# A change to a kernel

A Trainium2 kernel in raw Bass. Each change is traced through the code before it is run; then its result is given, and at the end why.

## The inputs

From the reference program:

~~~python
kernel_name = 'mk_sandwich_d1_jaxref_r8_db61d0'
~~~

The reference program's inputs, by name, type and shape:

~~~text
L0_attn_x: float32 [16, 256, 128]
L0_attn_ln1_g: float32 [2, 128]
L0_attn_ln1_b: float32 [2, 128]
L0_attn_wq: float32 [2, 128, 128]
L0_attn_bq: float32 [2, 128]
L0_attn_wk: float32 [2, 128, 128]
L0_attn_bk: float32 [2, 128]
L0_attn_wv: float32 [2, 128, 128]
L0_attn_bv: float32 [2, 128]
L0_attn_wo: float32 [2, 128, 128]
L0_attn_bo: float32 [2, 128]
L0_attn_ln2_g: float32 [2, 128]
L0_attn_ln2_b: float32 [2, 128]
L0_attn_w1: float32 [2, 128, 512]
L0_attn_b1: float32 [2, 512]
L0_attn_w2: float32 [2, 512, 128]
L0_attn_b2: float32 [2, 128]
L0_attn_lnf_g: float32 [128]
L0_attn_lnf_b: float32 [128]
L0_ffn_w_router: float32 [128, 32]
L0_ffn_w_gate: float32 [32, 128, 128]
L0_ffn_w_up: float32 [32, 128, 128]
L0_ffn_w_down: float32 [32, 128, 128]
~~~

## The kernel

This version passes the check below. Parts that the changes do not touch are left out, as marked.

~~~python
from contextlib import ExitStack
import numpy as np
import concourse.bass as bass
from concourse import mybir
F32 = mybir.dt.float32
BF16 = mybir.dt.bfloat16
U32 = mybir.dt.uint32
ALU = mybir.AluOpType
ACT = mybir.ActivationFunctionType
AX = mybir.AxisListType
P = 128
NB, T = 16, 256
H, HD = 16, 8
L = 2
FF = 512
NCH = FF // P
E, CAP = 32, 160
NT = NB * T // P
HALF = CAP // 2
# ... lines 20 to 24 left out
ROW_PROD = 64
ROW_ALL = 112
ROW_MAX = 113
# ... lines 28 to 34 stand in the diff
    krows = np.zeros((P, T), np.float32)
    for j in range(N_MASK):
        qrows[ROW_MASK + j, [3 * j, P + 1 + 3 * j]] = 1.0
        krows[ROW_MASK + j] = np.where(q < P, np.where(q > 3 * j, BIG, 0.0), np.where(q > P + 1 + 3 * j, BIG, 0.0))
    qrows[ROW_ALL] = (q % 3 == 0) & (q < P)
    krows[ROW_ALL] = np.where(q >= P, BIG, 0.0)
    krows[ROW_MAX:ROW_MAX + 3] = 1.0
# ... lines 42 to 49 stand in the diff
def item_at(n):
    if n < 0 or n > 2 * NB + 3 or n in (1, 3, 2 * NB, 2 * NB + 2):
# ... lines 52 to 54 left out
class Step:
    def __init__(self, s=None, i=None, c=0):
        def at(d):
            if i is None:
                return item_at(s + d)
# ... lines 60 to 73 stand in the diff
        _build(nc, ctx, ins, out)
def _build(nc, ctx, ins, out):
    def sb(name, shape, dt=F32):
        return ctx.enter_context(nc.sbuf_tensor(name, shape, dt))
# ... lines 78 to 80 left out
    def sem(name):
        if name not in sems:
            sems[name] = ctx.enter_context(nc.semaphore(name))
        return sems[name]
    def due(value):
        return not isinstance(value, int) or value > 0
    def hold(eng, value):
        if value is not None and not isinstance(value, int):
            if eng is nc.vector:
# ... lines 90 to 96 stand in the diff
    XR = sb("x_inner", [P, NT * P])
    qst = [sb(f"q_stack{p}", [P, H, T], BF16) for p in range(2)]
    kst = [sb(f"k_stack{p}", [P, H, T], BF16) for p in range(2)]
    vpad = [sb(f"v_pad{p}", [P, 2, H, 32]) for p in range(2)]
    probs = sb("probs", [P, 8, 2 * T])
    hn = sb("hn", [P, 2, P])
    hT = sb("hT", [P, T])
    qk32 = sb("qk32", [P, 2 * T])
    rest = sb("rest", [P, 2 * T])
    parts = sb("parts", [P, 3, 2 * T], BF16)
# ... lines 107 to 110 left out
    yraw = sb("yraw", [P, 2 * T])
    rden = sb("rden", [P, 2 * H])
    yn = sb("yn", [P, 2 * H, HD])
    yT = sb("yT", [P, T])
# ... lines 115 to 120 stand in the diff
    rs = {k: sb(f"rs_{k}", [P, 2, 2]) for k in bn}
    consts = {k: sb(f"c_{k}", [P, v.shape[1]]) for k, v in constants().items()}
    ident = consts["ident"]
# ... lines 124 to 127 left out
    wq = [sb(f"wq{l}", [P, P]) for l in range(L)]
    wk = [sb(f"wk{l}", [P, P]) for l in range(L)]
    wv = [sb(f"wv{l}", [P, P]) for l in range(L)]
# ... lines 131 to 137 stand in the diff
    wr = sb("wr", [P, E])
    zero = sb("zero", [P, 512])
    scratch = sb("scratch", [P, 5])
    wgate = sb("wgate", [P, E, P])
    wup = sb("wup", [P, E, P])
    wdown = sb("wdown", [P, E, P])
    logits = sb("logits", [P, NT * E])
    slot_in = sb("slot_in", [P, NT], U32)
# ... lines 146 to 161 left out
    sm_ps = [ps(f"sm_ps{i}", [P, 2, T]) for i in range(2)]
    pv_ps = ps("pv_ps", [P, 2 * T])
    mt_ps = ps("mt_ps", [P, 2, 512], BF16)
    ma_ps = ps("ma_ps", [P, 512])
    mb_ps = ps("mb_ps", [P, 512])
    block = ctx.enter_context(nc.Block())
    def x_of(buf, b):
        if isinstance(b, int):
            return buf[:, b * 2 * P:(b + 1) * 2 * P]
        return buf[:, bass.ds(b * (2 * P), 2 * P)]
    def tiles(ap):
        return ap.rearrange("p (t c) -> p t c", t=2)
    def tile_of(buf, b, t):
        if isinstance(b, int):
# ... lines 176 to 189 stand in the diff
        buf = (qst[0], qst[1], kst[0], kst[1])[q]
        return buf[0:HALF, :, :].rearrange("p h t -> p (h t)").bitcast(F32).rearrange("p (n c) -> p n c", c=P)
    def sync_tail(sp):
        sp.wait_ge(sem("scattered"), 16 * NT)
        for q in range(4):
            rows = xbuf_d[q * 8 * CAP:(q + 1) * 8 * CAP, :].rearrange("(n p) c -> p n c", p=HALF)
            sp.dma_start(expert_rows(q), rows).then_inc(sem(f"buf_in{q}"), 16)
        for e in range(E):
            sp.wait_ge(sem("y_out"), e + 1)
            rows = ybuf_d[e * CAP:(e + 1) * CAP, :].rearrange("(n p) c -> p n c", p=HALF)
# ... lines 200 to 209 left out
        pool.wait_ge(sem("xt"), NB)
# ... lines 211 to 273 left out
        link(dve.tensor_reduce(small["rev"][:, :], cd, AX.X, ALU.max))
        dve.tensor_tensor(oh, cd, wide(small["rev"][:, :]), ALU.is_equal).then_inc(sem("onehot"), 1)
# ... lines 276 to 279 left out
        for m, bank in enumerate((ma_ps, mb_ps)):
# ... lines 281 to 287 left out
        for m, bank in enumerate(sm_ps):
# ... lines 289 to 300 left out
        link(dve.tensor_tensor(small["to"][:, :], small["slot"][:, :], consts["dump"][:, :], ALU.subtract))
        link(dve.tensor_tensor(small["to"][:, :], small["to"][:, :], small["taken"][:, :], ALU.mult))
        link(dve.tensor_tensor(slot_in[:, :], small["to"][:, :], consts["dump"][:, :], ALU.add))
# ... lines 304 to 340 left out
        pe.wait_ge(sem("xt"), NB)
        pe.wait_ge(sem("exp"), 16 * 2 * NB)
        pe.wait_ge(sem("maxed"), 16 * 2 * NB)
        pe.wait_ge(sem("ffn_out"), 2 * NB)
# ... lines 345 to 355 left out
                pe.wait_ge(sem("gelu"), 4 * 2 * NB)
# ... lines 357 to 367 left out
        for m, bank in enumerate((ma_ps, mb_ps)):
# ... lines 369 to 402 left out
    def _(sp):
        xv = ins["L0_attn_x"].rearrange("b (t p) c -> p (b t) c", p=P)
        xo = XO[:, :].rearrange("p (n c) -> p n c", c=P)
        sp.dma_start(xo[:, 0:2, :], xv[:, 0:2, :]).then_inc(sem("x_first"), 16)
# ... lines 407 to 438 stand in the diff
            sp.dma_start(w[:, :, :], ins["L0_ffn_w_" + name].rearrange("e h f -> h e f")).then_inc(sem("experts_in"), 16)
        sp.wait_ge(sem("zeroed"), 1)
# ... lines 441 to 443 left out
        sp.dma_start(ybuf_d[DUMP:DUMP + P, :], zero[:, 0:P]).then_inc(sem("dram_zero"), 16)
# ... lines 445 to 460 stand in the diff
                         nm_rows[:, g, :]).then_inc(sem(f"max_in{g}"), 16)
        def step(w, _):
            if w.next is not None:
                read_stack(w.next, 1)
            if w.cur is not None:
                max_rows(w.cur, 1)
# ... lines 467 to 479 stand in the diff
                read_stack(w.proj, 0)
        run_steps(sp, step)
        sync_tail(sp)
    @block.gpsimd
    def _(pool):
# ... lines 485 to 495 left out
        pool.wait_ge(sem("scratch"), 1)
        def rstd(key, o, count):
            pool.wait_ge(sem(f"mv_{key}"), count)
            pool.tensor_tensor(rs[key][:, :, 0:1], mv[key][:, :, 1:2], eps_mh[:, :, 0:1], ALU.add).then_inc(sem(f"ve_{key}"), 1)
            pool.wait_ge(sem(f"ve_{key}"), o + 1)
            pool.tensor_tensor(rs[key][:, :, 1:2], rs[key][:, :, 0:1], eps_mh[:, :, 1:2], ALU.pow).then_inc(sem(f"rs_{key}"), 1)
        def normalize(key, o, count, dst, src, done):
            rstd(key, o, count)
            pool.tensor_tensor(dst, src, mv[key][:, :, 0:1].to_broadcast([P, 2, P]), ALU.subtract).then_inc(sem(f"sub_{key}"), 1)
            pool.wait_ge(sem(f"sub_{key}"), o + 1)
            pool.wait_ge(sem(f"rs_{key}"), o + 1)
# ... lines 507 to 521 stand in the diff
                pool.wait_ge(sem("f1_norm"), f + 1)
                pool.tensor_tensor(fin[:, :, :], fin[:, :, :], lnf[:, 0:1, :].to_broadcast([P, 2, P]), ALU.mult).then_inc(sem("f1_g"), 1)
                pool.wait_ge(sem("f1_g"), f + 1)
                pool.tensor_tensor(fin[:, :, :], fin[:, :, :], lnf[:, 1:2, :].to_broadcast([P, 2, P]), ALU.add).then_inc(sem("f1_b"), 1)
            if w.proj is not None:
                o = w.proj.o
                pool.wait_ge(sem("qk32"), o + 1)
# ... lines 529 to 535 stand in the diff
                normalize("f2", f, 2 * f + 2, fin[:, :, :], fin[:, :, :], "f2_norm")
# ... lines 537 to 554 stand in the diff
    def _(dve):
        dve.wait_ge(sem("setup_in"), 16 * N_LOADS)
        dve.tensor_copy(identb[:, :], ident[:, :]).then_inc(sem("dve_const"), 1)
        dve.tensor_copy(trib[:, :], consts["tri"][:, :]).then_inc(sem("dve_const"), 1)
        dve.memset(onesb[:, :], 1.0).then_inc(sem("dve_const"), 1)
        dve.memset(scratch[:, :], 0.0).then_inc(sem("scratch"), 1)
# ... lines 561 to 567 stand in the diff
                    last = dve.tensor_copy(buf[p][0:ROWS, h:h + 4, :],
                                           consts[key][0:ROWS, :].rearrange("p (o t) -> p o t", o=1).to_broadcast([ROWS, 4, T]))
        last.then_inc(sem("stack_const"), 1)
        for l in range(L):
# ... lines 572 to 577 stand in the diff
                src = buf[:, t, :] if b is None else tile_of(buf, b, t)
                dve.bn_stats(bn[key][:, t, :], src).then_inc(sem(f"bn_{key}"), 1)
        def aggregate(key, o):
            dve.wait_ge(sem(f"bn_{key}"), 2 * o + 2)
            hold(dve, o)
            for t in range(2):
                dve.bn_aggr(mv[key][:, t, :], bn[key][:, t, :]).then_inc(sem(f"mv_{key}"), 1)
# ... lines 585 to 587 left out
            dve.wait_ge(sem("maxed"), 16 * item.o + 8 * g + 8)
# ... lines 589 to 599 left out
        def minus_max_rows(item, g):
            c = 2 * item.o + g
            dve.wait_ge(sem("nm_mm"), c + 1)
            if due(16 * item.o):
                dve.wait_ge(sem(f"max_in{g}"), 16 * item.o)
            dve.tensor_copy(nm_rows[:, g, :], mt_ps[0:48, g, 0:P]).then_inc(sem("nm_rows"), 1)
        def step(w, _):
            for j in range(H):
                if w.next is not None:
                    o = w.next.o
                    dve.wait_ge(sem("sm_mm"), 16 * o + j + 1)
# ... lines 611 to 631 stand in the diff
                    src = ma_ps[:, :].rearrange("p (n r) -> p n r", r=32)
                    dve.reciprocal(rden[:, :].rearrange("p (n u) -> p n u", u=2), src[:, :, 16:18]).then_inc(sem("rden"), 1)
                    dve.wait_ge(sem("rden"), a.o + 1)
                    if due(a.o):
                        dve.wait_ge(sem("ynt_mm"), a.o)
                    dve.tensor_tensor(yn[:, :, :].rearrange("p (n u) d -> p n u d", u=2),
# ... lines 638 to 692 stand in the diff
    def _(act):
        def step(w, _):
            for j in range(H):
# ... lines 696 to 707 left out
                    act.activation(yraw[:, :], pv_ps[:, :], ACT.Copy).then_inc(sem("yraw"), 1)
                if j == 1 and w.next is not None:
# ... lines 710 to 714 left out
                    for u in range(2):
                        dst = vpad[c.p][:, :, :, :].rearrange("p t (n u) c -> p t n u c", u=2)[:, :, :, u, 8 * u:8 * u + HD]
# ... lines 717 to 764 stand in the diff
    @block.tensor
    def _(pe):
        pe.wait_ge(sem("setup_in"), 16 * N_LOADS)
# ... lines 768 to 775 stand in the diff
                b = a if masked else 1 - a
                x, y = (kst, qst) if transposed else (qst, kst)
                last = pe.matmul(bank[:, a, b * P:(b + 1) * P], x[item.p][rows, h, a * P:(a + 1) * P],
                                 y[item.p][rows, h, b * P:(b + 1) * P], start=True, stop=True)
            return last
        def weigh(item, q):
            pe.wait_ge(sem("exp"), 16 * item.o + 4 * q + 4)
            if q == 0:
                if due(item.o):
                    pe.wait_ge(sem("yraw"), item.o)
# ... lines 786 to 792 stand in the diff
                                     start=(u == 0 and t == 0), stop=(u == 1 and t == 1),
                                     tile_position=(0, 32 * g), skip_group_check=True)
            last.then_inc(sem("pv_mm"), 1)
        def turn_maxima(item, g):
            c = 2 * item.o + g
            pe.wait_ge(sem("nm_parts"), c + 1)
            if due(c):
# ... lines 800 to 812 stand in the diff
                        pe.wait_ge(sem("v_in"), k.o + 1)
# ... lines 814 to 862 stand in the diff
                        last = pe.transpose(mb_ps[:, t * P:(t + 1) * P], hn[:, t, :], ident[:, :])
# ... lines 864 to 873 stand in the diff
                        last = pe.transpose(ma_ps[:, m * P:(m + 1) * P], yraw[:, n * P:(n + 1) * P], ident[:, :])
                    last.then_inc(sem("yt_mm"), 1)
                if j == 4 and w.proj is not None:
                    c = w.proj
                    pe.wait_ge(sem("hT"), c.o + 1)
                    for side, wt in enumerate((wq, wk)):
                        last = pe.matmul(mb_ps[:, side * T:(side + 1) * T], wt[c.l][:, :], hT[:, :], start=True, stop=True)
# ... lines 881 to 927 stand in the diff
                                 "w1", "b1", "w2", "b2", "lnf_g", "lnf_b")]
# ... lines 929 to 943 left out
~~~

## The check

Each version is built for the chip and then run in the instruction-level simulator with its race detector on. The run must end, and the outputs must be finite and agree with the reference within bounds. A version can fail by a data race, a semaphore race, a deadlock, NaN or inf, wrong values, a read of memory that it has not written, or a refusal by the build. The simulator fills memory that was never written with NaN and refuses most reads of bytes that still belong to an earlier tile.

## Change 1, to the kernel above

~~~diff
--- before.py
+++ after.py
@@ -28,7 +28,7 @@
 ROWS = 116
 BLOCKS = [(0, 0), (0, 1), (0, 2), (1, 0), (1, 1), (2, 0)]
 DUMP = E * CAP
-FIRST_LOOP, LAST_LOOP = 3, 13
+FIRST_LOOP, LAST_LOOP = 4, 13
 def constants():
     q = np.arange(T)
     qrows = np.zeros((P, T), np.float32)
@@ -42,8 +42,10 @@
     ident = np.eye(P, dtype=np.float32)
     tri = np.triu(np.ones((P, P), np.float32))
     rev = np.tile(E - np.arange(E, dtype=np.float32), (P, 1))
+    order = np.arange(P).reshape(2, 2, 4, HD).transpose(0, 2, 1, 3).reshape(-1)
+    perm = np.eye(P, dtype=np.float32)[:, order]
     dump = DUMP + np.arange(NT, dtype=np.float32)[None, :] * P + np.arange(P, dtype=np.float32)[:, None]
-    return {"qrows": qrows, "krows": krows, "ident": ident, "tri": tri, "rev": rev, "dump": dump}
+    return {"qrows": qrows, "krows": krows, "ident": ident, "tri": tri, "rev": rev, "dump": dump, "perm": perm}
 class Item:
     def __init__(self, n, o, b, layer, parity):
         self.n, self.o, self.b, self.l, self.p = n, o, b, layer, parity
@@ -60,14 +62,17 @@
             k = c + d
             b = i + k // 2 if k % 2 == 0 else i + (k - 5) // 2
             return Item(None, 2 * i + (k - 2), b, k % 2, k % 2)
+        self.pre = at(3)
+        self.raw = self.pre if self.pre is not None and self.pre.l == 0 else None
+        self.proj = at(2)
+        self.next = at(1)
         self.cur = at(0)
-        self.next = at(1)
-        self.proj = at(2)
-        raw = at(4)
-        self.raw = raw if raw is not None and raw.l == 0 else None
         self.post = at(-1)
         self.last = at(-2)
-        self.final = self.last if self.last is not None and self.last.l == 1 else None
+        self.old = at(-3)
+        old, oldest = self.old, at(-4)
+        self.final = old if old is not None and old.l == 1 else None
+        self.router = oldest if oldest is not None and oldest.l == 1 else None
 def build(nc, ins, out):
     ctx = ExitStack()
     with ctx:
@@ -90,7 +95,7 @@
                 eng.tensor_copy(scratch[:, 0:1], scratch[:, 1:2])
             else:
                 eng.tensor_tensor(scratch[:, 2:3], scratch[:, 3:4], scratch[:, 4:5], ALU.add)
-    parts_d = [nc.dram_tensor(f"parts_d{p}", (2, 3, HD, H, T), BF16, kind="Internal").ap() for p in range(2)]
+    parts_d = [nc.dram_tensor(f"parts_d{p}", (3, 2, HD, H, T), BF16, kind="Internal").ap() for p in range(2)]
     xbuf_d = nc.dram_tensor("xbuf_d", (DUMP + NB * T, P), F32, kind="Internal").ap()
     ybuf_d = nc.dram_tensor("ybuf_d", (DUMP + P, P), F32, kind="Internal").ap()
     XO = sb("x_outer", [P, NT * P])
@@ -115,6 +120,7 @@
     hn2 = sb("hn2", [P, 2, P])
     h2T = sb("h2T", [P, T])
     gel = sb("gel", [P, NCH, T])
+    w_in = gel[:, :, :].rearrange("p k t -> p (k t)").rearrange("p (n c) -> p n c", c=P)
     fin = sb("fin", [P, 2, P])
     bn = {k: sb(f"bn_{k}", [P, 2, 6]) for k in ("raw", "proj", "post", "f1", "f2", "f3")}
     mv = {k: sb(f"mv_{k}", [P, 2, 2]) for k in bn}
@@ -131,7 +137,7 @@
     wo = [sb(f"wo{l}", [P, P]) for l in range(L)]
     w1 = [sb(f"w1{l}", [P, FF]) for l in range(L)]
     w2 = [sb(f"w2{l}", [P, NCH, P]) for l in range(L)]
-    cols = [sb(f"cols{l}", [P, 7 + NCH]) for l in range(L)]
+    cols = sb("cols", [P, 7 + NCH, L])
     bo_row = [sb(f"bo_row{l}", [P, 2, P]) for l in range(L)]
     b2_row = [sb(f"b2_row{l}", [P, 2, P]) for l in range(L)]
     lnf = sb("lnf", [P, 2, P])
@@ -176,14 +182,14 @@
             return buf[:, (2 * b + t) * P:(2 * b + t + 1) * P]
         return buf[:, bass.ds(b * (2 * P) + t * P, P)]
     def run_steps(eng, step):
-        for s in range(-4, 2 * FIRST_LOOP):
+        for s in range(-3, 2 * FIRST_LOOP):
             step(Step(s), None)
         with eng.Fori(FIRST_LOOP, LAST_LOOP + 1) as i:
             for c in range(2):
                 step(Step(i=i, c=c), (i, c))
-        for s in range(2 * LAST_LOOP + 2, 2 * NB + 6):
+        for s in range(2 * LAST_LOOP + 2, 2 * NB + 8):
             step(Step(s), None)
-    N_LOADS = 6 + L * (4 + 48 + 6 + NCH + 4) + 3
+    N_LOADS = len(consts) + L * (6 + 2 + 1 + 4) + 5 + 3
     def xt_tile(n):
         return XR[:, n * P:(n + 1) * P]
     def expert_rows(q):
@@ -407,32 +413,26 @@
         loads = []
         for k in consts:
             loads.append((consts[k][:, :], ins["const_" + k]))
+        for n, name in ((0, "ln1_g"), (1, "ln1_b"), (4, "ln2_g"), (5, "ln2_b"), (6, "bv")):
+            loads.append((cols[:, n, :].rearrange("p (l o) -> p l o", o=1), ins["L0_attn_" + name].rearrange("l (p o) -> p l o", o=1)))
         for l in range(L):
-            col = lambda name: ins["L0_attn_" + name][l].rearrange("(p o) -> p o", o=1)
             row = lambda name: ins["L0_attn_" + name][l:l + 1, :].to_broadcast([P, P])
-            loads += [(wq[l][:, :], ins["L0_attn_wq"][l]), (wk[l][:, :], ins["L0_attn_wk"][l]),
-                      (w1[l][:, :], ins["L0_attn_w1"][l]),
-                      (w2[l][:, :, :], ins["L0_attn_w2"][l].rearrange("(k p) n -> p k n", p=P))]
-            for s in range(2):
-                for u in range(2):
-                    for g in range(4):
-                        a = 64 * s + 16 * g + 8 * u
-                        c = 64 * s + 32 * u + 8 * g
-                        loads.append((wv[l][:, a:a + HD], ins["L0_attn_wv"][l][:, c:c + HD]))
-                        loads.append((wo[l][a:a + HD, :], ins["L0_attn_wo"][l][c:c + HD, :]))
-                        loads.append((cols[l][a:a + HD, 6:7], col("bv")[c:c + HD, :]))
-            for n, name in enumerate(("ln1_g", "ln1_b", "bq", "bk", "ln2_g", "ln2_b")):
-                loads.append((cols[l][:, n:n + 1], col(name)))
-            for c in range(NCH):
-                loads.append((cols[l][:, 7 + c:8 + c], ins["L0_attn_b1"][l, c * P:(c + 1) * P].rearrange("(p o) -> p o", o=1)))
+            for n, name in ((2, "bq"), (3, "bk")):
+                loads.append((cols[:, n, l:l + 1], ins["L0_attn_" + name][l].rearrange("(h d o) -> d h o", h=H, o=1)))
+            for n, name in enumerate(("wq", "wk", "wv", "wo")):
+                loads.append((w_in[:, 4 * l + n, :], ins["L0_attn_" + name][l]))
+            loads += [(w1[l][:, :], ins["L0_attn_w1"][l]),
+                      (w2[l][:, :, :], ins["L0_attn_w2"][l].rearrange("(k p) n -> p k n", p=P)),
+                      (cols[:, 7:7 + NCH, l:l + 1], ins["L0_attn_b1"][l].rearrange("(k p o) -> p k o", p=P, o=1))]
             for t in range(2):
                 loads.append((bo_row[l][:, t, :], row("bo")))
                 loads.append((b2_row[l][:, t, :], row("b2")))
         loads.append((lnf[:, 0, :], ins["L0_attn_lnf_g"].rearrange("(o c) -> o c", o=1).to_broadcast([P, P])))
         loads.append((lnf[:, 1, :], ins["L0_attn_lnf_b"].rearrange("(o c) -> o c", o=1).to_broadcast([P, P])))
         loads.append((wr[:, :], ins["L0_ffn_w_router"]))
-        for dst, src in loads:
-            sp.dma_start(dst, src).then_inc(sem("setup_in"), 16)
+        with nc.allow_non_contiguous_dma(reason="a vector goes to one element a partition"):
+            for dst, src in loads:
+                sp.dma_start(dst, src).then_inc(sem("setup_in"), 16)
         assert len(loads) == N_LOADS, len(loads)
         sp.dma_start(xo[:, 2:, :], xv[:, 2:, :]).then_inc(sem("x_rest"), 16)
         for w, name in ((wgate, "gate"), (wup, "up"), (wdown, "down")):
@@ -445,16 +445,17 @@
         def read_stack(item, g):
             hs = slice(8 * g, 8 * g + 8)
             d = parts_d[item.p]
-            if due(16 * item.o - 32 + 8 * g + 8):
+            sp.wait_ge(sem("stack_const"), 1)
+            if g == 0:
+                sp.wait_ge(sem("parts_out"), 16 * item.o + 16)
+            if (g == 1 or isinstance(item.o, int)) and due(16 * item.o - 32 + 8 * g + 8):
                 sp.wait_ge(sem("st_mm"), 16 * item.o - 32 + 8 * g + 8)
-            sp.wait_ge(sem("stack_const"), 1)
-            sp.wait_ge(sem("parts_out"), 96 * item.o + 96)
-            for n, (a, _) in enumerate(BLOCKS):
-                sp.dma_start(qst[item.p][ROW_PROD + 8 * n:ROW_PROD + 8 * n + 8, hs, :],
-                             d[0, a][:, hs, :]).then_inc(sem(f"stack_in{g}"), 16)
-            for n, m in ((0, 3), (3, 2), (5, 1)):
-                sp.dma_start(kst[item.p][ROW_PROD + 8 * n:ROW_PROD + 8 * (n + m), hs, :],
-                             d[1, 0:m].rearrange("a d h t -> (a d) h t")[:, hs, :]).then_inc(sem(f"stack_in{g}"), 16)
+            for n, m, a in ((0, 3, 0), (3, 2, 1), (5, 1, 2)):
+                rows = slice(ROW_PROD + 8 * n, ROW_PROD + 8 * (n + m))
+                q = d[a, 0:1][:, :, hs, :].rearrange("n d h t -> n d (h t)")
+                sp.dma_start(qst[item.p][rows, hs, :], q.to_broadcast([m, HD, 8 * T])).then_inc(sem(f"stack_in{g}"), 16)
+                k = d[0:m, 1][:, :, hs, :].rearrange("n d h t -> n d (h t)")
+                sp.dma_start(kst[item.p][rows, hs, :], k).then_inc(sem(f"stack_in{g}"), 16)
         def max_rows(item, g):
             sp.wait_ge(sem("nm_rows"), 2 * item.o + g + 1)
             sp.dma_start(qst[item.p][ROW_MAX:ROW_MAX + 3, 8 * g:8 * g + 8, :],
@@ -467,13 +468,11 @@
             if w.proj is not None:
                 c = w.proj
                 if isinstance(c.o, int):
-                    if due(144 * (c.o - 1)):
-                        sp.wait_ge(sem("stack_in1"), 144 * (c.o - 1))
+                    if due(96 * (c.o - 1)):
+                        sp.wait_ge(sem("stack_in1"), 96 * (c.o - 1))
                 sp.wait_ge(sem("parts"), c.o + 1)
-                for a in range(3):
-                    for side in range(2):
-                        sp.dma_start(parts_d[c.p][side, a].rearrange("d h t -> h d t"),
-                                     parts[:, a, side * T:(side + 1) * T]).then_inc(sem("parts_out"), 16)
+                sp.dma_start(parts_d[c.p].rearrange("a s d h t -> (d h) (a s) t"),
+                             parts[:, :, :].rearrange("p a (s t) -> p (a s) t", s=2)).then_inc(sem("parts_out"), 16)
             if w.next is not None:
                 max_rows(w.next, 0)
             if w.proj is not None:
@@ -507,15 +506,9 @@
             hold(pool, o)
             pool.tensor_tensor(dst, dst, rs[key][:, :, 1:2].to_broadcast([P, 2, P]), ALU.mult).then_inc(sem(done), 1)
         def step(w, _):
-            if w.proj is not None:
-                o = w.proj.o
-                if due(o):
-                    pool.wait_ge(sem("hn_mm"), o)
-                normalize("proj", o, 2 * o + 2, hn[:, :, :], tiles(x_of(XR, w.proj.b)), "hn")
-            if w.post is not None:
-                a = w.post
-                pool.wait_ge(sem("setup_bo"), L)
-                pool.tensor_tensor(tiles(x_of(XR, a.b)), tiles(x_of(XR, a.b)), bo_row[a.l][:, :, :], ALU.add).then_inc(sem("bo_add"), 1)
+            if w.router is not None:
+                f = w.router.b
+                normalize("f3", f, 2 * f + 2, tiles(x_of(XR, f)), tiles(x_of(XO, f)), "xt")
             if w.final is not None:
                 f = w.final.b
                 normalize("f1", f, 2 * f + 2, fin[:, :, :], tiles(x_of(XR, f)), "f1_norm")
@@ -529,7 +522,12 @@
                 if due(o):
                     pool.wait_ge(sem("part1"), o)
                 pool.tensor_tensor(rest[:, :], qk32[:, :], parts[:, 0, :], ALU.subtract).then_inc(sem("rest"), 1)
-                pool.wait_ge(sem("part1"), o + 1)
+            if w.post is not None:
+                a = w.post
+                pool.wait_ge(sem("setup_bo"), L)
+                pool.tensor_tensor(tiles(x_of(XR, a.b)), tiles(x_of(XR, a.b)), bo_row[a.l][:, :, :], ALU.add).then_inc(sem("bo_add"), 1)
+            if w.proj is not None:
+                pool.wait_ge(sem("part1"), w.proj.o + 1)
                 pool.tensor_tensor(parts[:, 2, :], rest[:, :], parts[:, 1, :], ALU.subtract).then_inc(sem("parts"), 1)
             if w.final is not None:
                 f = w.final.b
@@ -537,18 +535,20 @@
                 pool.wait_ge(sem("f2_norm"), f + 1)
                 hold(pool, f)
                 pool.tensor_tensor(tiles(x_of(XO, f)), tiles(x_of(XO, f)), fin[:, :, :], ALU.add).then_inc(sem("x_attn"), 1)
+            if w.raw is not None:
+                r = w.raw.b
+                normalize("raw", r, 2 * r + 2, tiles(x_of(XR, r)), tiles(x_of(XO, r)), "x_inner")
+            if w.pre is not None:
+                o = w.pre.o
+                if due(o):
+                    pool.wait_ge(sem("hn_mm"), o)
+                normalize("proj", o, 2 * o + 2, hn[:, :, :], tiles(x_of(XR, w.pre.b)), "hn")
             if w.post is not None:
                 a = w.post
                 if due(a.o):
                     pool.wait_ge(sem("hn2_mm"), a.o)
                 normalize("post", a.o, 2 * a.o + 2, hn2[:, :, :], tiles(x_of(XR, a.b)), "hn2")
                 pool.tensor_tensor(tiles(x_of(XR, a.b)), tiles(x_of(XR, a.b)), b2_row[a.l][:, :, :], ALU.add).then_inc(sem("b2_add"), 1)
-            if w.final is not None:
-                f = w.final.b
-                normalize("f3", f, 2 * f + 2, tiles(x_of(XR, f)), tiles(x_of(XO, f)), "xt")
-            if w.raw is not None:
-                r = w.raw.b
-                normalize("raw", r, 2 * r + 2, tiles(x_of(XR, r)), tiles(x_of(XO, r)), "x_inner")
         run_steps(pool, step)
         pool_tail(pool)
     @block.vector
@@ -561,7 +561,15 @@
         dve.memset(nm_parts[:, :, :, :], 0.0).then_inc(sem("scratch"), 1)
         dve.wait_ge(sem("scratch"), 2)
         for l in range(L):
-            dve.tensor_copy(yraw[:, l * P:(l + 1) * P], cols[l][:, 6:7].to_broadcast([P, P])).then_inc(sem("bv_wide"), 1)
+            for n, w in ((0, wq), (1, wk)):
+                dve.tensor_copy(w[l][:, :].rearrange("p (d h) -> p d h", h=H),
+                                w_in[:, 4 * l + n, :].rearrange("p (h d) -> p d h", h=H)).then_inc(sem("w_order"), 1)
+            for s in range(2):
+                half = slice(64 * s, 64 * s + 64)
+                dve.tensor_copy(wv[l][:, half].rearrange("p (g u d) -> p g u d", g=4, u=2),
+                                w_in[:, 4 * l + 2, half].rearrange("p (u g d) -> p g u d", g=4, u=2)).then_inc(sem("w_order"), 1)
+        for l in range(L):
+            dve.tensor_copy(yraw[:, l * P:(l + 1) * P], cols[:, 6, l:l + 1].to_broadcast([P, P])).then_inc(sem("bv_wide"), 1)
         for p in range(2):
             for buf, key in ((qst, "qrows"), (kst, "krows")):
                 for h in range(0, H, 4):
@@ -572,6 +580,9 @@
             dve.wait_ge(sem("bo_mm"), L)
             dve.tensor_tensor(bo_row[l][:, :, :], bo_row[l][:, :, :], ma_ps[:, l * P:(l + 1) * P].rearrange(
                 "p (o c) -> p o c", o=1).to_broadcast([P, 2, P]), ALU.add).then_inc(sem("setup_bo"), 1)
+        for l in range(L):
+            dve.wait_ge(sem("wo_order_mm"), L)
+            dve.tensor_copy(wo[l][:, :], mb_ps[:, l * P:(l + 1) * P]).then_inc(sem("w_order"), 1)
         def stats(key, buf, b):
             hold(dve, b)
             for t in range(2):
@@ -611,21 +622,32 @@
                     dve.tensor_reduce(maxes[w.next.p][:, j, :], sm_ps[j % 2][:, :, :], AX.X, ALU.max).then_inc(sem("maxed"), 1)
                 if j == 0 and w.cur is not None:
                     minus_max(w.cur, 1)
-                if j == 0 and w.proj is not None:
-                    if w.proj.l == 0:
-                        dve.wait_ge(sem("x_inner"), w.proj.b + 1)
-                    if due(w.proj.o):
-                        dve.wait_ge(sem("sub_proj"), w.proj.o)
-                    stats("proj", XR, w.proj.b)
-                if j == 1 and w.proj is not None:
-                    aggregate("proj", w.proj.o)
-                if j == 2 and w.cur is not None:
+                if j == 1 and w.router is not None:
+                    f = w.router.b
+                    dve.wait_ge(sem("x_attn"), f + 1)
+                    if due(f):
+                        dve.wait_ge(sem("sub_f3"), f)
+                    stats("f3", XO, f)
+                    aggregate("f3", f)
+                if j == 1 and w.final is not None:
+                    f = w.final.b
+                    dve.wait_ge(sem("ffn_out"), w.final.o + 1)
+                    if due(f):
+                        dve.wait_ge(sem("sub_f1"), f)
+                    stats("f1", XR, f)
+                    aggregate("f1", f)
+                if j == 3 and w.cur is not None:
                     minus_max_rows(w.cur, 1)
-                if j == 2 and w.last is not None:
-                    e = w.last
-                    dve.wait_ge(sem("w2_mm"), e.o + 1)
-                    dve.wait_ge(sem("b2_add"), e.o + 1)
-                    dve.tensor_tensor(x_of(XR, e.b), ma_ps[:, 0:2 * P], x_of(XR, e.b), ALU.add).then_inc(sem("ffn_out"), 1)
+                if j == 2 and w.raw is not None:
+                    r = w.raw.b
+                    if isinstance(r, int) and r == 0:
+                        dve.wait_ge(sem("x_first"), 16)
+                    elif isinstance(r, int) and r == 1:
+                        dve.wait_ge(sem("x_rest"), 16)
+                    if due(r):
+                        dve.wait_ge(sem("sub_raw"), r)
+                    stats("raw", XO, r)
+                    aggregate("raw", r)
                 if j == 4 and w.post is not None:
                     a = w.post
                     dve.wait_ge(sem("yt_mm"), a.o + 1)
@@ -638,55 +660,44 @@
                                       src[:, :, 0:16].rearrange("p n (u d) -> p n u d", u=2),
                                       rden[:, :].rearrange("p (n u o) -> p n u o", u=2, o=1).to_broadcast([P, H, 2, HD]),
                                       ALU.mult).then_inc(sem("yn"), 1)
-                if j == 5 and w.final is not None:
-                    f = w.final.b
-                    dve.wait_ge(sem("ffn_out"), w.final.o + 1)
-                    if due(f):
-                        dve.wait_ge(sem("sub_f1"), f)
-                    stats("f1", XR, f)
-                    aggregate("f1", f)
-                if j == 6 and w.proj is not None:
+                if j == 7 and w.proj is not None:
                     dve.wait_ge(sem("rest"), w.proj.o + 1)
                     dve.tensor_copy(parts[:, 1, :], rest[:, :]).then_inc(sem("part1"), 1)
                 if j == 8 and w.next is not None:
                     minus_max(w.next, 0)
-                if j == 9 and w.post is not None:
-                    a = w.post
-                    dve.wait_ge(sem("wo_mm"), a.o + 1)
-                    dve.wait_ge(sem("bo_add"), a.o + 1)
-                    dve.tensor_tensor(x_of(XR, a.b), ma_ps[:, 0:2 * P], x_of(XR, a.b), ALU.add).then_inc(sem("attn_out"), 1)
-                    dve.wait_ge(sem("attn_out"), a.o + 1)
-                    if due(a.o):
-                        dve.wait_ge(sem("sub_post"), a.o)
-                    stats("post", XR, a.b)
-                if j == 10 and w.post is not None:
-                    aggregate("post", w.post.o)
-                if j == 10 and w.next is not None:
-                    minus_max_rows(w.next, 0)
-                if j == 11 and w.final is not None:
+                if j == 8 and w.final is not None:
                     f = w.final.b
                     dve.wait_ge(sem("f1_b"), f + 1)
                     if due(f):
                         dve.wait_ge(sem("sub_f2"), f)
                     stats("f2", fin, None)
                     aggregate("f2", f)
-                if j == 15 and w.final is not None:
-                    f = w.final.b
-                    dve.wait_ge(sem("x_attn"), f + 1)
-                    if due(f):
-                        dve.wait_ge(sem("sub_f3"), f)
-                    stats("f3", XO, f)
-                    aggregate("f3", f)
-                if j == 15 and w.raw is not None:
-                    r = w.raw.b
-                    if isinstance(r, int) and r == 0:
-                        dve.wait_ge(sem("x_first"), 16)
-                    elif isinstance(r, int) and r == 1:
-                        dve.wait_ge(sem("x_rest"), 16)
-                    if due(r):
-                        dve.wait_ge(sem("sub_raw"), r)
-                    stats("raw", XO, r)
-                    aggregate("raw", r)
+                if j == 10 and w.next is not None:
+                    minus_max_rows(w.next, 0)
+            if w.last is not None:
+                e = w.last
+                dve.wait_ge(sem("w2_mm"), e.o + 1)
+                dve.wait_ge(sem("b2_add"), e.o + 1)
+                dve.tensor_tensor(x_of(XR, e.b), ma_ps[:, 0:2 * P], x_of(XR, e.b), ALU.add).then_inc(sem("ffn_out"), 1)
+            if w.pre is not None:
+                if w.pre.l == 0:
+                    dve.wait_ge(sem("x_inner"), w.pre.b + 1)
+                elif w.last is not None:
+                    dve.wait_ge(sem("ffn_out"), w.last.o + 1)
+                if due(w.pre.o):
+                    dve.wait_ge(sem("sub_proj"), w.pre.o)
+                stats("proj", XR, w.pre.b)
+                aggregate("proj", w.pre.o)
+            if w.post is not None:
+                a = w.post
+                dve.wait_ge(sem("wo_mm"), a.o + 1)
+                dve.wait_ge(sem("bo_add"), a.o + 1)
+                dve.tensor_tensor(x_of(XR, a.b), ma_ps[:, 0:2 * P], x_of(XR, a.b), ALU.add).then_inc(sem("attn_out"), 1)
+                dve.wait_ge(sem("attn_out"), a.o + 1)
+                if due(a.o):
+                    dve.wait_ge(sem("sub_post"), a.o)
+                stats("post", XR, a.b)
+                aggregate("post", a.o)
         run_steps(dve, step)
         vector_tail(dve)
     @block.scalar
@@ -717,48 +728,48 @@
                         src = ma_ps[:, 0:2 * P].rearrange("p (t n u d) -> p t n u d", t=2, u=2, d=HD)[:, :, :, u, :]
                         last = act.activation(dst, src, ACT.Copy)
                     last.then_inc(sem("v_in"), 1)
-                if j == 3 and w.proj is not None:
+                if j == 2 and w.proj is not None:
                     c = w.proj
                     act.wait_ge(sem("hn_mm"), c.o + 1)
                     if due(c.o):
                         act.wait_ge(sem("v_mm"), c.o)
-                    act.activation(hT[:, :], mb_ps[:, 0:T], ACT.Identity, scale=cols[c.l][:, 0:1],
-                                   bias=cols[c.l][:, 1:2]).then_inc(sem("hT"), 1)
-                if j == 5 and w.proj is not None:
+                    act.activation(hT[:, :], mb_ps[:, 0:T], ACT.Identity, scale=cols[:, 0, c.l:c.l + 1],
+                                   bias=cols[:, 1, c.l:c.l + 1]).then_inc(sem("hT"), 1)
+                if j == 4 and w.proj is not None:
                     c = w.proj
                     act.wait_ge(sem("qk_mm"), c.o + 1)
                     if due(c.o):
                         act.wait_ge(sem("rest"), c.o)
-                    if due(96 * c.o):
-                        act.wait_ge(sem("parts_out"), 96 * c.o)
+                    if due(16 * c.o):
+                        act.wait_ge(sem("parts_out"), 16 * c.o)
                     for side in range(2):
                         half = slice(side * T, (side + 1) * T)
-                        bias = cols[c.l][:, 2 + side:3 + side]
+                        bias = cols[:, 2 + side, c.l:c.l + 1]
                         act.activation(qk32[:, half], mb_ps[:, half], ACT.Identity, bias=bias)
                         last = act.activation(parts[:, 0, half], mb_ps[:, half], ACT.Identity, bias=bias)
                     last.then_inc(sem("qk32"), 1)
-                if j == 7 and w.post is not None:
-                    a = w.post
-                    act.wait_ge(sem("ynt_mm"), a.o + 1)
-                    if due(a.o):
-                        act.wait_ge(sem("wo_mm"), a.o)
-                    act.activation(yT[:, :], mb_ps[:, 0:T], ACT.Copy).then_inc(sem("yT"), 1)
-                if j == 13 and w.post is not None:
-                    a = w.post
+                if j == 6 and w.last is not None:
+                    a = w.last
                     act.wait_ge(sem("hn2_mm"), a.o + 1)
                     if due(2 * a.o):
                         act.wait_ge(sem("u_mm"), 2 * a.o)
-                    act.activation(h2T[:, :], mb_ps[:, 0:T], ACT.Identity, scale=cols[a.l][:, 4:5],
-                                   bias=cols[a.l][:, 5:6]).then_inc(sem("h2T"), 1)
-                if j == 15 and w.post is not None:
-                    a = w.post
+                    act.activation(h2T[:, :], mb_ps[:, 0:T], ACT.Identity, scale=cols[:, 4, a.l:a.l + 1],
+                                   bias=cols[:, 5, a.l:a.l + 1]).then_inc(sem("h2T"), 1)
+                if j == 8 and w.last is not None:
+                    a = w.last
                     if due(a.o):
                         act.wait_ge(sem("w2_mm"), a.o)
                     for c in range(NCH):
                         act.wait_ge(sem("u_mm"), 2 * a.o + 1 + c // 2)
                         src = (ma_ps, mb_ps)[c // 2]
                         act.activation(gel[:, c, :], src[:, (c % 2) * T:(c % 2 + 1) * T], ACT.Gelu,
-                                       bias=cols[a.l][:, 7 + c:8 + c]).then_inc(sem("gelu"), 1)
+                                       bias=cols[:, 7 + c, a.l:a.l + 1]).then_inc(sem("gelu"), 1)
+                if j == 13 and w.post is not None:
+                    a = w.post
+                    act.wait_ge(sem("ynt_mm"), a.o + 1)
+                    if due(a.o):
+                        act.wait_ge(sem("wo_mm"), a.o)
+                    act.activation(yT[:, :], mb_ps[:, 0:T], ACT.Copy).then_inc(sem("yT"), 1)
         act.wait_ge(sem("setup_in"), 16 * N_LOADS)
         run_steps(act, step)
         scalar_tail(act)
@@ -768,8 +779,12 @@
         pe.wait_ge(sem("dve_const"), 3)
         pe.wait_ge(sem("bv_wide"), L)
         for l in range(L):
-            pe.matmul(ma_ps[:, l * P:(l + 1) * P], yraw[:, l * P:(l + 1) * P], wo[l][:, :],
+            pe.matmul(ma_ps[:, l * P:(l + 1) * P], yraw[:, l * P:(l + 1) * P], w_in[:, 4 * l + 3, :],
                       start=True, stop=True).then_inc(sem("bo_mm"), 1)
+            pe.matmul(mb_ps[:, l * P:(l + 1) * P], consts["perm"][:, :], w_in[:, 4 * l + 3, :],
+                      start=True, stop=True).then_inc(sem("wo_order_mm"), 1)
+        pe.wait_ge(sem("setup_bo"), L)
+        pe.wait_ge(sem("w_order"), 5 * L)
         def scores(bank, item, h, maxima, masked, transposed):
             rows = slice(0 if masked else ROW_PROD, ROWS if maxima else ROW_MAX)
             for a in range(2):
@@ -786,7 +801,7 @@
             s, u = q // 2, q % 2
             for t in range(2):
                 for g in range(4):
-                    h = 16 * 0 + 8 * s + 4 * u + g
+                    h = 8 * s + 4 * u + g
                     last = pe.matmul(pv_ps[32 * g:32 * g + 32, s * T:(s + 1) * T],
                                      vpad[item.p][:, t, 8 * s + 2 * g + u, :],
                                      probs[:, h % 8, t * T:(t + 1) * T],
@@ -800,13 +815,21 @@
                 pe.wait_ge(sem("nm_rows"), c)
             pe.transpose(mt_ps[:, g, 0:P], nm_parts[:, g, :, :].rearrange("p a b -> p (a b)"),
                          identb[:, :]).then_inc(sem("nm_mm"), 1)
+        def row_scores(k, h):
+            if h % 8 == 0:
+                if due(96 * (k.o + 1)):
+                    pe.wait_ge(sem(f"stack_in{h // 8}"), 96 * (k.o + 1))
+            if due(16 * k.o + h - 1):
+                pe.wait_ge(sem("maxed"), 16 * k.o + h - 1)
+            scores(sm_ps[h % 2], k, h, False, True, False)
+            scores(sm_ps[h % 2], k, h, False, False, False).then_inc(sem("sm_mm"), 1)
         def step(w, _):
             for j in range(H):
                 if w.cur is not None:
                     k = w.cur
                     if j % 8 == 0:
-                        if due(144 * (k.o + 1)):
-                            pe.wait_ge(sem(f"stack_in{j // 8}"), 144 * (k.o + 1))
+                        if due(96 * (k.o + 1)):
+                            pe.wait_ge(sem(f"stack_in{j // 8}"), 96 * (k.o + 1))
                         if due(16 * (k.o + 1)):
                             pe.wait_ge(sem(f"max_in{j // 8}"), 16 * (k.o + 1))
                     if j == 0:
@@ -814,49 +837,33 @@
                     if due(16 * k.o + j - 1):
                         pe.wait_ge(sem("exp"), 16 * k.o + j - 1)
                     scores(st_ps[j % 2], k, j, True, True, True)
-                if w.next is not None:
-                    k = w.next
-                    if j % 8 == 0:
-                        if due(144 * (k.o + 1)):
-                            pe.wait_ge(sem(f"stack_in{j // 8}"), 144 * (k.o + 1))
-                    if due(16 * k.o + j - 1):
-                        pe.wait_ge(sem("maxed"), 16 * k.o + j - 1)
-                    scores(sm_ps[j % 2], k, j, False, True, False)
-                    scores(sm_ps[j % 2], k, j, False, False, False).then_inc(sem("sm_mm"), 1)
+                if w.next is not None and j <= 10:
+                    row_scores(w.next, j)
                 if w.cur is not None:
                     scores(st_ps[j % 2], w.cur, j, True, False, True).then_inc(sem("st_mm"), 1)
+                if w.next is not None and j in (10, 11, 12):
+                    for h in {10: (11, 12, 13), 11: (14,), 12: (15,)}[j]:
+                        row_scores(w.next, h)
                 if j == 1 and w.post is not None:
                     weigh(w.post, 3)
-                if j == 1 and w.cur is not None:
-                    turn_maxima(w.cur, 1)
                 if j == 1 and w.next is not None:
                     c = w.next
                     if w.last is not None:
-                        pe.wait_ge(sem("gelu"), 4 * w.last.o + 2)
+                        pe.wait_ge(sem("attn_out"), w.last.o + 1)
                     else:
                         if due(c.o):
                             pe.wait_ge(sem("v_in"), c.o)
-                        if w.post is not None and due(w.post.o):
-                            pe.wait_ge(sem("ffn_out"), w.post.o)
+                        if w.old is not None:
+                            pe.wait_ge(sem("ffn_out"), w.old.o + 1)
                     for t in range(2):
                         last = pe.matmul(ma_ps[:, t * P:(t + 1) * P], hT[:, t * P:(t + 1) * P], wv[c.l][:, :],
                                          start=True, stop=True)
                     last.then_inc(sem("v_mm"), 1)
-                if j == 2 and w.last is not None:
-                    e = w.last
-                    if w.next is not None:
-                        pe.wait_ge(sem("v_in"), w.next.o + 1)
-                    pe.wait_ge(sem("gelu"), 4 * e.o + 4)
-                    for t in range(2):
-                        for c in range(NCH):
-                            last = pe.matmul(ma_ps[:, t * P:(t + 1) * P], gel[:, c, t * P:(t + 1) * P],
-                                             w2[e.l][:, c, :], start=(c == 0), stop=(c == NCH - 1))
-                    last.then_inc(sem("w2_mm"), 1)
+                if j == 2 and w.cur is not None:
+                    turn_maxima(w.cur, 1)
                 if j == 2 and w.proj is not None:
                     c = w.proj
-                    if w.last is not None:
-                        pe.wait_ge(sem("gelu"), 4 * w.last.o + 4)
-                    elif due(c.o):
+                    if due(c.o):
                         pe.wait_ge(sem("qk32"), c.o)
                     pe.wait_ge(sem("hn"), c.o + 1)
                     for t in range(2):
@@ -864,10 +871,12 @@
                     last.then_inc(sem("hn_mm"), 1)
                 if j == 3 and w.post is not None:
                     a = w.post
-                    if due(a.o):
-                        pe.wait_ge(sem("ffn_out"), a.o)
-                    if w.last is None and w.next is not None:
+                    if w.next is not None:
                         pe.wait_ge(sem("v_in"), w.next.o + 1)
+                    elif w.last is not None:
+                        pe.wait_ge(sem("attn_out"), w.last.o + 1)
+                    elif w.old is not None:
+                        pe.wait_ge(sem("ffn_out"), w.old.o + 1)
                     pe.wait_ge(sem("yraw"), a.o + 1)
                     for n in range(4):
                         m = 2 * (n % 2) + n // 2
@@ -881,47 +890,63 @@
                     last.then_inc(sem("qk_mm"), 1)
                 if j == 5 and w.cur is not None:
                     weigh(w.cur, 0)
-                if j == 6 and w.post is not None:
-                    a = w.post
+                if j == 6 and w.last is not None:
+                    a = w.last
                     if w.proj is not None:
                         pe.wait_ge(sem("qk32"), w.proj.o + 1)
+                    pe.wait_ge(sem("hn2"), a.o + 1)
+                    for t in range(2):
+                        last = pe.transpose(mb_ps[:, t * P:(t + 1) * P], hn2[:, t, :], ident[:, :])
+                    last.then_inc(sem("hn2_mm"), 1)
+                if j == 8 and w.last is not None:
+                    a = w.last
+                    if w.post is not None:
+                        pe.wait_ge(sem("yn"), w.post.o + 1)
+                    elif w.next is not None:
+                        pe.wait_ge(sem("v_in"), w.next.o + 1)
                     else:
-                        if due(4 * a.o):
-                            pe.wait_ge(sem("gelu"), 4 * a.o)
-                        if w.next is not None:
+                        pe.wait_ge(sem("attn_out"), a.o + 1)
+                    pe.wait_ge(sem("h2T"), a.o + 1)
+                    for m, bank in enumerate((ma_ps, mb_ps)):
+                        for c in range(2):
+                            last = pe.matmul(bank[:, c * T:(c + 1) * T], w1[a.l][:, (2 * m + c) * P:(2 * m + c + 1) * P],
+                                             h2T[:, :], start=True, stop=True)
+                        last.then_inc(sem("u_mm"), 1)
+                if j == 9 and w.cur is not None:
+                    weigh(w.cur, 1)
+                if j == 9 and w.next is not None:
+                    turn_maxima(w.next, 0)
+                if j == 12 and w.last is not None:
+                    e = w.last
+                    pe.wait_ge(sem("gelu"), 4 * e.o + 4)
+                    for t in range(2):
+                        for c in range(NCH):
+                            last = pe.matmul(ma_ps[:, t * P:(t + 1) * P], gel[:, c, t * P:(t + 1) * P],
+                                             w2[e.l][:, c, :], start=(c == 0), stop=(c == NCH - 1))
+                    last.then_inc(sem("w2_mm"), 1)
+                if j == 13 and w.cur is not None:
+                    weigh(w.cur, 2)
+                if j == 13 and w.post is not None:
+                    a = w.post
+                    if w.last is None:
+                        if w.proj is not None:
+                            pe.wait_ge(sem("qk32"), w.proj.o + 1)
+                        elif w.next is not None:
                             pe.wait_ge(sem("qk32"), w.next.o + 1)
                     pe.wait_ge(sem("yn"), a.o + 1)
                     yv = yn[:, :, :].rearrange("p (t m) d -> p t (m d)", t=2)
                     for t in range(2):
                         last = pe.transpose(mb_ps[:, t * P:(t + 1) * P], yv[:, t, :], ident[:, :])
                     last.then_inc(sem("ynt_mm"), 1)
-                if j == 8 and w.post is not None:
+                if j == 15 and w.post is not None:
                     a = w.post
+                    if w.last is not None:
+                        pe.wait_ge(sem("ffn_out"), w.last.o + 1)
                     pe.wait_ge(sem("yT"), a.o + 1)
                     for t in range(2):
                         last = pe.matmul(ma_ps[:, t * P:(t + 1) * P], yT[:, t * P:(t + 1) * P], wo[a.l][:, :],
                                          start=True, stop=True)
                     last.then_inc(sem("wo_mm"), 1)
-                if j == 9 and w.cur is not None:
-                    weigh(w.cur, 1)
-                if j == 9 and w.next is not None:
-                    turn_maxima(w.next, 0)
-                if j == 12 and w.post is not None:
-                    a = w.post
-                    pe.wait_ge(sem("hn2"), a.o + 1)
-                    for t in range(2):
-                        last = pe.transpose(mb_ps[:, t * P:(t + 1) * P], hn2[:, t, :], ident[:, :])
-                    last.then_inc(sem("hn2_mm"), 1)
-                if j == 13 and w.cur is not None:
-                    weigh(w.cur, 2)
-                if j == 14 and w.post is not None:
-                    a = w.post
-                    pe.wait_ge(sem("h2T"), a.o + 1)
-                    for m, bank in enumerate((ma_ps, mb_ps)):
-                        for c in range(2):
-                            last = pe.matmul(bank[:, c * T:(c + 1) * T], w1[a.l][:, (2 * m + c) * P:(2 * m + c + 1) * P],
-                                             h2T[:, :], start=True, stop=True)
-                        last.then_inc(sem("u_mm"), 1)
         run_steps(pe, step)
         tensor_tail(pe)
 _INS = ["L0_attn_" + n for n in ("x", "ln1_g", "ln1_b", "wq", "bq", "wk", "bk", "wv", "bv", "wo", "bo", "ln2_g", "ln2_b",
~~~

### Trace

1. Hunks in order.
- `FIRST_LOOP` goes 3→4.
- `constants` gains `perm`.
- `Step` adds `pre` (+3), `old` (-3) and `router` (-4). `raw` becomes `pre` with layer 0, and `final` comes from `old`.
- `parts_d` becomes (3,2,HD,H,T). `w_in` is a view of `gel`. `cols` becomes one [P,11,2] tensor.
- `run_steps` covers -3..39 and `N_LOADS` is new. The loads are rewritten.
- `read_stack` uses six DMAs (96 per item and group) and drops the `st_mm` wait of group 0 in the loop and the `parts_out` wait of group 1. `parts_out` is one DMA (16 per item).
- Pool order changes: router, f1, qk split with `bo_add` inside, f2, raw, pre, post.
- Vector setup reorders wq, wk, wv and wo. Its stats move, and `ffn_out`, `pre` and `attn_out` go after the head loop.
- Scalar: hT j2, qk32 j4, h2T j6 and gelu j8 (for `last`), yT j13.
- Tensor: `perm` matmuls, `row_scores` finishing by j12, and ma/mb uses reordered.

2. Item arithmetic. Valid n are 0,2,4..31,33,35. The loop formula gives o = 2i+k-2, which is right only from n=4. At i=4, c=0, d=-4: n=4, o=2, correct. With i=3 it would have met n=2, hence the new bound. At i=13, c=1, d=3: n=30, o=28, b=15, correct. Router at s=9 (i=4, c=1, k=-3): b = 4+(-8)//2 = 0, and n=5 is block 0. Step -3 has `pre` n=0; step 39 has `router` n=35. All items get every stage.

3. Load count. Constants 7; shared columns 5; per layer 2+4+3+4 = 13, and 6+2+1+4 = 13; final 3. `N_LOADS` = 7+26+8 = 41, so the assert holds. The lines that create `const_perm` as an input are left out; consts are otherwise driven by `constants()`.

4. Weight order. parts_d is written as `"a s d h t -> (d h) (a s) t"`, so partition 16d+h must hold head h, dim d. wq copies `(h d)` to `(d h)`, and bq is loaded as `"(h d o) -> d h o"`: they agree. For wo, out row i is wo[order[i]]; order sends (s,g,u,d) to (s,u,g,d), which is the old a=64s+16g+8u from c=64s+32u+8g. wv uses the same permutation. bv and `w_in[:, 4*l+3]` are both in natural order, so `bo_mm` keeps its sum. Closed.

5. Setup ordering. Is `w_in` overwritten early? `gel` is first written after `u_mm`, and the tensor queue first waits `w_order` ≥ 10 and `setup_bo` ≥ 2. Increments per layer: wq, wk, two wv halves, wo = 5; 5L = 10. The wo copy reads mb_ps after `wo_order_mm` ≥ 2, and later mb writers come after `w_order`. The engines use different banks meanwhile (ma for bo, mb for wo). No wait depends on a later one.

6. Stack contents. For (n,m,a) = (0,3,0),(3,2,1),(5,1,2), q rows repeat part a, and k rows take parts 0..m-1. That is exactly `BLOCKS`. The stride-zero DMA source here, in `parts_d`, is allowed: the Trainium skill's DMA page says a source may repeat. Destinations name each element once. Each part moves 8 heads × 256 contiguous elements, so element counts match (24×2048 for m=3).

7. The dropped wait. In the loop, `read_stack(w.proj,0)` no longer waits `st_mm`, yet it overwrites heads 0-7 of the parity that `cur` is using. Does anything order it? The queue first ran `max_rows(w.next,0)`, waiting `nm_rows` 2o+1. That comes from `minus_max_rows(w.next,0)` at vector j=10, after `nm_mm`, raised by `turn_maxima(w.next,0)` at tensor j=9, after the masked scores j=0..8. The Trainium skill's TensorE page says matmuls complete in program order. So heads 0-7 are read. Outside the loop the wait remains.

8. `stack_in` counts. Can item o+1 fill item o's wait? For group 0, the same `nm_rows` wait needs the tensor engine past the previous `stack_in0` wait. For group 1, the `st_mm` 16(o-1) wait implies tensor j=15 of the previous step, past `row_scores` h=8. At the start, item 1 has no due wait, but step 0's `max_rows(cur,1)` already required item 0's group 1. Distinguished.

9. parts_d reuse without a loop wait: `max_rows(cur,1)` precedes the write in the sync queue, and needs all sixteen row scores of `cur`, hence both its reads. Group 1 needs no own `parts_out` wait because group 0 waited on the same queue.

10. Bank ma_ps in one steady step: v at j1 (after `attn_out` of last), yt j3 (after `v_in`), u first half j8 (after `yn`), w2 j12 (after all four `gelu`), wo j15 (after `ffn_out`). Each earlier reader is waited for. Gaps: s=3 has no `last`, but `old`=0 gives `ffn_out` ≥ 1; s=33 u waits `attn_out`; s=36 yt waits `ffn_out` of old n=33. Closed.

11. Bank mb_ps: hn j2, qk j4 (after `hT`), hn2 j6 (after `qk32`), u second half j8 (after `h2T`), ynt j13 (`gelu` waited at j12). Before the next hn, `yT` was waited at j15. At s=34 with no `last` or `proj`, ynt waits next's `qk32`. At s=35 hn2 without `proj` follows the `yT` wait of s=34.

12. Could the head loop deadlock? Tensor j10 issues rows 11-13, needing `maxed` up to 12, so vector through j=11. Vector j7 needs `rest`, from scalar j4 and tensor j4; j8 needs `f1_b`, from vector j1 via pool; j10 needs `nm_mm`, tensor j9. All are earlier. Tensor j15 waits `ffn_out`, which follows vector's loop, whose last `sm_mm` is issued at tensor j12. Scalar j8 needs tensor j8, which needs scalar j6 and vector j4. No cycle.

13. Pool against vector. `pre` with layer 0 waits `x_inner`; pool does raw before pre, after f2 (vector j8). Layer 1: n=s+3 has the same block as `last` n=s-2, for example 5 and 0, 35 and 30; `ffn_out` is raised just before. `sub_proj`, `sub_f1`, `sub_f3` and `sub_raw` guard stat buffers. `hn` is rewritten only after `hn_mm` ≥ o. `x_attn` for a router item came one step earlier. `b2_add` follows `mv_post`, and `ffn_out` waits for it.

14. Remaining buffers. hT is overwritten after `v_mm` ≥ c.o; qk32 after `rest` ≥ c.o; parts after `parts_out` ≥ 16·c.o; h2T after `u_mm`; yT after `wo_mm`. The act v write into vpad, same parity as `post`, waits `v_mm`, issued after `weigh(post,3)`. Growth from `perm` is 512 bytes a partition; the total cannot be formed.

15. Forecast: no fault was found. The riskiest access is the looped group-0 overwrite of qst/kst, closed by `sp.wait_ge(sem("nm_rows"), 2 * item.o + g + 1)`. Residual risk sits in the DMA shape forms and the omitted lines.

Verdict before the run: it passes the check (chance of passing: 80 in 100).

### Result

The version failed with a data race.

~~~text
RaceCondition: Single-core race (core 0)
WRITE(scratch) without proper synchronization with prior op WRITE(scratch) which is DVE instruction #383, but this WRITE is only synchronized with DVE instructions through #382.
Prior Instruction I-2426 : DVE TensorCopy wait:S[bn_f3]>=R[DVE_tmp_2233] out=[dt.float32@scratch_set:[[5, 128], [1, 1]]] in=[dt.float32@scratch_set+1:[[5, 128], [1, 1]]] 
Current Instruction I-2436 : DVE TensorCopy wait:S[sub_raw]>=R[DVE_tmp_2433] out=[dt.float32@scratch_set:[[5, 128], [1, 1]]] in=[dt.float32@scratch_set+1:[[5, 128], [1, 1]]] 
~~~

## Trying a fix

Both parties are the vector `tensor_copy` on `scratch` that `hold` emits for a loop value. #383, the prior one, waits on `bn_f3`: it is in `aggregate("f3", f)`. The current one waits on `sub_raw`: it is in `stats("raw", XO, r)`. The `bn_f3` wait covers Vector instructions only through the second `bn_stats`, #382. At c=1 router (k=-3) and raw (k=4) coexist. The change put them at j=1 and j=2; between them `sm_mm` rests on older `maxed` counts, and `sub_raw` on the earlier raw item. Nothing proves #383 complete. A wait on a vector instruction after #383 is needed: `mv_f3` at `2 * f + 2` counts both `bn_aggr`. Later holds follow `rden`, `bn`, `ffn_out` or `attn_out` waits; across steps, likely `minus_max` orders them.

~~~diff
--- before.py
+++ after.py
@@ -630,4 +630,5 @@
                     stats("f3", XO, f)
                     aggregate("f3", f)
+                    dve.wait_ge(sem("mv_f3"), 2 * f + 2)
                 if j == 1 and w.final is not None:
                     f = w.final.b
~~~

The wait counts two `mv_f3` increments per block, the same `2 * f + 2` that the pool uses, so it is reached only after both `bn_aggr`, which follow #383. The raw `hold` is then ordered. Its producers are already issued, so it cannot deadlock, and no memory is added. The run stopped in the first loop pass; later passes, the drained steps and the tail are untested, which is the main risk. Chance of passing: 77 in 100.

The patched version passed the check.

The run confirms that the added wait on `mv_f3` closes the reported race and that no further fault shows in the check (not run on a chip). For the check it cures the fault by a real order, and no part of the change is taken back. The vector queue now waits for both `bn_aggr` before j=2. The same wait at the end of `aggregate` would serve all its keys (not run). The try calls a wait on an instruction after #383 needed; an increment on #383 itself, and a wait for it, would also order the pair (not run). That `minus_max` orders the holds across steps rests on left-out lines.

## Why change 1 failed

The check's rule, as the message applies it: a Vector write needs a wait covering the earlier Vector write to the same bytes, or an explicit drain between them, even on one queue.

Before the change, `final` had k = c-2 and carried f3 in c=1, while `raw` had k = c+4 and fell in c=0, so their holds never met in one step.

A chip's results should not suffer (not run): the printed `memset` zeroes `scratch`, both copies write that zero, and no printed line reads column 0. The Trainium skill's VectorE page warns of unwaited same-engine reads after writes; the pair here is two writes of one value.

On a chip. Only the checker objects to this; by the code and the pages no harm to the result on a chip follows (not run).

The trace in hindsight. Step 13 is incomplete. "`sub_proj`, `sub_f1`, `sub_f3` and `sub_raw` guard stat buffers" looks at statistics only. `hold`, called inside both `stats` and `aggregate`, was never visited, so its writes to `scratch` were not checked. Step 14, headed "Remaining buffers", also left `scratch` out, although the body of `hold` is printed.

Step 2 had placed a router at c=1; doing the same for `raw` gives that step too. Listing the Vector holds in it and asking which wait covers each predecessor shows the gap that the patched version fills.

The kernel before the change had the same `hold`. After f3 the next step's `minus_max(w.cur, 1)` came before the proj hold. Part of its body is left out, so that a wait there covered the f3 hold is likely, not shown. Step 15's forecast and the verdict were wrong: "no fault was found" rested on an incomplete list of writes.

To carry over. When stages are reordered on one engine, list the helper's dummy writes as well as the real buffers. For each neighbouring pair to the same bytes, name the wait that covers the earlier write, in each loop parity.
